# A change to a kernel

A Trainium2 kernel in Tile. Each change is traced through the code before it is run; then its result is given, and at the end why.

## The inputs

From the reference program:

~~~python
kernel_name = 'mk_adaln_d1_jaxref_r4_ee8f5a'
_drawn_inputs = setup_inputs
def setup_inputs(seed: int=0):
    np.random.seed(seed)
    _w = jnp.asarray
    def _L0_attn_setup():
        import jax, jax.numpy as jnp
        import numpy as np
        DIM = 256
        HEADS = 16
        HEAD_DIM = DIM // HEADS
        SCALE = float(HEAD_DIM ** (-0.25))
        ROPE_BASE = 10000.0
        def apply_rope(x):
            B, N, H, D = x.shape
            half = D // 2
            inv_freq = 1.0 / ROPE_BASE ** (jnp.arange(half, dtype=jnp.float32) / half)
            freqs = jnp.arange(N, dtype=jnp.float32)[:, None] * inv_freq[None, :]
            cos = jnp.cos(freqs)[None, :, None, :].astype(x.dtype)
            sin = jnp.sin(freqs)[None, :, None, :].astype(x.dtype)
            x1, x2 = (x[..., :half], x[..., half:])
            return jnp.concatenate([x1 * cos - x2 * sin, x1 * sin + x2 * cos], axis=-1)
        key = jax.random.key(seed)
        k1, k2, k3 = jax.random.split(key, 3)
        x = jax.random.normal(k1, (4, 1024, DIM), dtype=jnp.float32)
        w_qkv = jax.random.normal(k2, (DIM, 3 * DIM), dtype=jnp.float32) * 0.02
        w_out = jax.random.normal(k3, (DIM, DIM), dtype=jnp.float32) * 0.02
        return {'x': x, 'w_qkv': w_qkv, 'w_out': w_out}
    _L0_attn_in = _L0_attn_setup()
    def _L0_ffn_setup():
        import jax, jax.numpy as jnp
        import numpy as np
        B, S, D, H, E = (2, 512, 256, 1024, 8)
        key = jax.random.key(seed)
        k0, k1, k2, k3 = jax.random.split(key, 4)
        x = jax.random.normal(k0, (B, S, D), dtype=jnp.float32)
        router_w = jax.random.normal(k1, (E, D), dtype=jnp.float32) * 0.02
        w1 = jax.random.normal(k2, (E, D, H), dtype=jnp.float32) * 0.02
        w2 = jax.random.normal(k3, (E, H, D), dtype=jnp.float32) * 0.02
        return {'x': x, 'router_w': router_w, 'w1': w1, 'w2': w2}
    _L0_ffn_in = _L0_ffn_setup()
    _L0_c = _w((lambda *s: np.random.randn(*s).astype(np.float32) * 0.05)(8, 256))
    _L0_wmod = _w((lambda *s: np.random.randn(*s).astype(np.float32) * 0.05)(256, 6 * 256) * 256 ** (-0.5))
    _d = {'L0_attn_x': _L0_attn_in['x'], 'L0_attn_w_qkv': _L0_attn_in['w_qkv'], 'L0_attn_w_out': _L0_attn_in['w_out'], 'L0_ffn_router_w': _L0_ffn_in['router_w'], 'L0_ffn_w1': _L0_ffn_in['w1'], 'L0_ffn_w2': _L0_ffn_in['w2'], 'L0_c': _L0_c, 'L0_wmod': _L0_wmod}
    _x0 = _d['L0_attn_x']
    _d['L0_attn_x'] = jax.random.normal(jax.random.fold_in(jax.random.key(seed), 1), (8, 512, 256), dtype=_x0.dtype)
    del _x0
    return _d
def setup_inputs(seed=0):
    import zlib
    import numpy as np
    out = dict(_drawn_inputs(seed))
    spreads = {}
    factors = {'L0_attn_w_qkv': 8.0,
     'L0_attn_w_out': 8.0,
     'L0_ffn_router_w': 3.299,
     'L0_ffn_w1': 2.946,
     'L0_ffn_w2': 2.867,
     'L0_c': 2.839,
     'L0_wmod': 2.832}
    for name, (base, spread) in spreads.items():
        noise = np.random.default_rng([zlib.crc32(name.encode()), seed]).standard_normal(out[name].shape)
        drawn = base * np.exp(spread * noise) if base else spread * noise
        out[name] = jnp.asarray(drawn.astype(out[name].dtype))
    for name, factor in factors.items():
        out[name] = (out[name] * factor).astype(out[name].dtype)
    return out
~~~

## The kernel

This version passes the check below. Parts that the changes do not touch are left out, as marked.

~~~python
from contextlib import ExitStack
from heapq import heappop, heappush
import concourse.bass as bass
import concourse.tile as tile
from concourse import mybir
from concourse.bass import IndirectOffsetOnAxis, ds, ts
from concourse.masks import make_identity, make_upper_triangular
from concourse._compat import with_exitstack
F32 = mybir.dt.float32
I32 = mybir.dt.int32
AF = mybir.ActivationFunctionType
ALU = mybir.AluOpType
AX = mybir.AxisListType
PSUM = bass.MemoryType.PSUM
DRAM = bass.MemoryType.DRAM
P = 128
HEADS = 16
HD = 16
HALF = HD // 2
Q = 32
PAIR = 2 * HD
GH = P // HD
LN_EPS = 1e-5
FLOOR = 0.25
LARGE = 2.0**96
XS = 4
LEVEL = {
    "open": 0, "early": 0, "middle": 0, "late": 0, "rows": 0, "route": 0, "scatter": 0, "plan": 0
}
TAKE = [(1, 1), (5, 1), (3, 1), (2, 2), (2, 2), (2, 2), (4, 2), (0, 1)]
class Later:
    def __init__(self, tile_, shape, steps, part=None):
        self.tile, self.shape, self.steps, self.part = tile_, list(shape), steps, part
    def _then(self, shape, name, *args, **kw):
        return Later(self.tile, shape, self.steps + [(name, args, kw)], self.part)
    def of(self, part):
        return Later(self.tile, self.shape, self.steps, part)
    def __getitem__(self, index):
# ... lines 39 to 50 left out
    def rearrange(self, pattern, **sizes):
        def terms(side):
            out, group = [], None
            for w in side.replace("(", " ( ").replace(")", " ) ").split():
                if w == "(":
                    group = []
                elif w == ")":
                    out.append(group)
                    group = None
                elif group is not None:
                    group.append(w)
                else:
                    out.append([w])
            return out
        left, right = (terms(s) for s in pattern.split("->"))
        known = dict(sizes)
        for group, n in zip(left, self.shape):
            free = [w for w in group if w not in known]
            for w in group:
                n = n // known[w] if w in known else n
            if free:
                known[free[0]] = n
        shape = []
        for group in right:
            n = 1
            for w in group:
                n *= known[w]
            shape.append(n)
        return self._then(shape, "rearrange", pattern, **sizes)
    def unsqueeze(self, at):
        return self._then(self.shape[:at] + [1] + self.shape[at:], "unsqueeze", at)
    def to_broadcast(self, shape):
        return self._then(shape, "to_broadcast", shape)
    def bitcast(self, dtype):
        return self._then(self.shape, "bitcast", dtype)
    @property
    def free(self):
        n = 1
        for s in self.shape[1:]:
            n *= s
        return n
    def now(self):
        ap = self.tile.now()
        for name, args, kw in self.steps:
            ap = getattr(ap, name)(*args, **kw)
        return ap
def now(a):
    if isinstance(a, Later):
        return a.now()
    if isinstance(a, Place):
        return a.now()
    return a
class Place(Later):
    def __init__(self, pool, shape, dtype, tag, bufs, name):
        Later.__init__(self, self, shape, [])
        self.pool, self.dtype, self.tag, self.bufs, self.name = pool, dtype, tag, bufs, name
        self.ap, self.users, self.left, self.held = None, [], 0, False
        self.writes, self.reads = {}, {}
    def now(self):
        if self.ap is None:
            self.ap = self.pool.tile(
                self.shape, self.dtype, tag=self.tag, name=self.name, bufs=self.bufs
            )
        return self.ap
class Work:
    def __init__(self, at, engine, us, level, give):
        self.at, self.engine, self.us, self.level, self.give = at, engine, us, level, give
        self.behind, self.ahead, self.tiles = set(), [], []
        self.table, self.landing, self.bytes, self.indirect = None, 0.0, 0, False
        self.end = None
    def __lt__(self, other):
        return (self.level, self.at) < (other.level, other.at)
class Plan:
    SIGNAL = 0.2
    NEXT = {"DVE": 0.08, "ACT": 0.1}
    DRAIN = {"PE": 0.16}
    TABLE = 1.3
    RATE = 0.26
    def __init__(self, tc, before=None):
        self.tc, self.works, self.level, self.open = tc, [], 0, None
        self.before = set(before.works) if before else set()
    def tile(self, pool, shape, tag, name, bufs=1, dtype=F32):
        return Place(pool, shape, dtype, tag, bufs, name)
    def do(self, engine, us, give, r=(), w=(), after=(), landing=0.0, mb=0.0, table=None, hold=()):
        work = Work(len(self.works), engine, us, self.level, give)
        work.landing, work.bytes, work.table = landing, mb, table
        self.works.append(work)
        self._uses(work, r, w)
        for h in hold:
            self._use(work, h)
        work.behind |= {a for a in after if a is not None}
        return work
    def _use(self, work, tile_):
        if tile_ not in work.tiles:
            work.tiles.append(tile_)
            tile_.users.append(work)
# ... lines 147 to 167 left out
    def group(self, engine, us, hold=(), w=()):
        return Group(self, engine, us, hold, w)
    def call(self, engine, us, method, out, *args, table=None, **kw):
        reads = [a for a in list(args) + list(kw.values()) if isinstance(a, Later)]
        def give():
            return method(now(out), *[now(a) for a in args], **{k: now(a) for k, a in kw.items()})
        if self.open is not None:
            self.open.add(give, reads, [out])
            return None
        return self.do(engine, us, give, reads, [out], table=table)
    def run(self):
        for w in self.works:
            w.behind -= self.before
            w.waits = len(w.behind)
            for b in w.behind:
                b.ahead.append(w)
# ... lines 184 to 191 left out
        events, table, channel, order, clock = [], None, 0.0, [], 0.0
# ... lines 193 to 261 left out
        self.order = order
        return order
class Group:
    def __init__(self, plan, engine, us, hold, writes):
        self.plan, self.engine, self.us, self.hold = plan, engine, us, hold
        self.gives, self.reads, self.writes = [], [], list(writes)
    def add(self, give, reads, writes):
        self.gives.append(give)
        self.reads += reads
        self.writes += writes
    def __enter__(self):
        self.plan.open = self
        return self
    def __exit__(self, *_):
        self.plan.open = None
        self.work = self.plan.do(
            self.engine, self.us, lambda: [g() for g in self.gives],
            self.reads, self.writes, hold=self.hold,
        )
# ... lines 281 to 295 left out
):
    nc = tc.nc
    B, S, D = x.shape
    E, _, H = w1.shape
    NC = S // P
    KD = D // P
    NH = H // P
    TOK = B * S
    CAP = TOK + P
    ROW = 2 * D + 1 + E
    TID, CW, GATE = D, D + 1, D + 1 + E
# ... lines 307 to 312 left out
    NONE = E * CAP
    SINGLES = E
    PAIRS = (most - taken - SINGLES + 1) // 2
    NB = PAIRS + SINGLES
    FIRST = 2
    LAST = 5
    MORE = SINGLES // 2
    assert PAIRS >= FIRST + E + LAST
    NBMAX = NB
    cpool = ctx.enter_context(tc.tile_pool(name="const", bufs=1))
    wpool = ctx.enter_context(tc.tile_pool(name="experts", bufs=3))
    p1 = ctx.enter_context(tc.tile_pool(name="p1", bufs=1))
    p2 = ctx.enter_context(tc.tile_pool(name="p2", bufs=2))
    pb = ctx.enter_context(tc.tile_pool(name="pb", bufs=3))
    ps = ctx.enter_context(tc.tile_pool(name="ps", bufs=1, space=PSUM))
    dram = ctx.enter_context(tc.tile_pool(name="dram", bufs=1, space=DRAM))
    slots = dram.tile([NONE + 2 * P, ROW], F32, tag="slots", name="slots")
    acc = dram.tile([TOK + 2 * P, D], F32, tag="acc", name="acc")
    modd = dram.tile([B, 4 * D], F32, tag="modd", name="modd")
    SYNC = mybir.DependencyInfo(mybir.DependencyClass.Sync, mybir.DependencyReason.DATA)
    scattered = []
    gathered = []
    added = []
    copied = []
    def apart(inst, others, why):
        for o in others:
            tc.declare_no_dep(inst.ins, o.ins, reason=why)
    def behind(inst, others, why):
        for o in others:
            tc.add_manual_dep(inst.ins, o.ins.name, SYNC, reason=why)
    L = Plan(tc)
    between = cpool.tile([1, 1], F32, tag="between", name="between")
    def bank(name, tag, bufs):
        return L.tile(ps, [P, 512], tag, name, bufs)
    def late_bank(name):
        return bank(name, "late", 4)
    def early_bank(name):
        return bank(name, "early", 3)
    V, A, T, G = nc.vector, nc.scalar, nc.tensor, nc.gpsimd
    def dve(method, out_, *args, us=None, **kw):
        if us is None:
            us = 0.15 + 0.00104 * out_.free
        return L.call("DVE", us, method, out_, *args, **kw)
    def act(out_, in_, func, us=None, **kw):
        if us is None:
            us = 0.22 + 0.00075 * out_.free + (0.1 if "scale" in kw or "bias" in kw else 0.0)
        table = func if func in (AF.Exp, AF.Gelu) else None
        return L.call("ACT", us, A.activation, out_, in_, func, table=table, **kw)
    def pool(method, out_, *args, us=None, **kw):
        if us is None:
            us = 0.12 + 0.0024 * out_.free
        return L.call("POOL", us, method, out_, *args, **kw)
    def copy(out_, in_):
        return L.call("ACT", 0.22 + 0.00075 * out_.free, A.copy, out_, in_)
    def product(out_, a, b, **kw):
        L.call("PE", 0.0, T.matmul, out_, a, b, **kw)
    def turn(out_, in_):
        L.call("PE", 0.0, T.transpose, out_, in_, ident)
    L.level = -100
    cs = L.tile(cpool, [P, KD, B], "cs", "cs")
    wm = [L.tile(wpool, [P, 6 * D], "w1", f"wmod_{k}", 3) for k in range(KD)]
    wqkv = L.tile(cpool, [P, KD, 3 * D], "wqkv", "wqkv_sb")
    ropec, ropes = (L.tile(cpool, [P, NC, HD], f"rope{i}", f"rope{i}_sb") for i in "cs")
    wout = L.tile(cpool, [P, KD, D], "wout", "wout_sb")
    rw = L.tile(cpool, [P, KD, E], "rw", "rw_sb")
    xs = {}
    def load(view, source, mb, after=()):
        L.do(
            "SP", 0.45, lambda: nc.sync.dma_start(out=view.now(), in_=source), w=[view],
            after=after, landing=1.6, mb=mb,
        )
    def load_x(b, cc=None, after=()):
        if b not in xs:
            xs[b] = L.tile(p2, [P, NC, D], "x", f"x_{b}", XS)
        source = x[b].rearrange("(c p) d -> p c d", p=P)
        if cc is None:
            load(xs[b], source, 0.5, after)
        else:
            load(xs[b][:, cc, :].of(cc), source[:, cc, :], 0.125, after)
# ... lines 392 to 406 left out
    ident = cpool.tile([P, P], F32, tag="ident", name="ident")
    make_identity(nc, ident)
    causal = cpool.tile([P, P], F32, tag="causal", name="causal")
    make_upper_triangular(nc, causal, val=1.0, diag=True)
    earlier = cpool.tile([P, P], F32, tag="earlier", name="earlier")
    make_upper_triangular(nc, earlier, val=1.0, diag=False)
    ones = cpool.tile([P, P], F32, tag="ones", name="ones")
    nc.vector.memset(ones, 1.0)
    own = cpool.tile([P, GH, HD], F32, tag="own", name="own")
# ... lines 416 to 424 left out
    parity = cpool.tile([P, 2], F32, tag="parity", name="parity")
# ... lines 426 to 428 left out
    power = cpool.tile([P, NC], F32, tag="power", name="power")
    nc.vector.memset(power, -0.5)
    vzs = []
    for i in range(3):
        vz = L.tile(cpool, [P, HEADS // 2, 4, HD], f"vz{i}", f"vz{i}")
        nc.gpsimd.memset(vz.now(), 0.0)
        vzs.append(vz)
    least = cpool.tile([P, E, E], F32, tag="least", name="least")
    upto = cpool.tile([P, E, E], F32, tag="upto", name="upto")
# ... lines 438 to 444 left out
    def numbers(shape, pattern, base, step, name):
        t = cpool.tile(shape, F32, tag=name, name=name)
        nc.gpsimd.iota(
            t, pattern=pattern, base=base, channel_multiplier=step,
            allow_small_or_imprecise_dtypes=True,
        )
        return t
    first_slot = numbers([P, E], [[CAP, E]], 0, 0, "first_slot")
    first_slots = numbers([P, E], [[CAP, E]], 0, 1, "first_slots")
    which = numbers([P, 2, E], [[1, 2], [0, E]], 0, 0, "which")
# ... lines 455 to 458 left out
    zeros = cpool.tile([P, ROW], F32, tag="zeros", name="zeros")
    nc.vector.memset(zeros, 0.0)
    count = L.tile(cpool, [P, E], "count", "count")
    done = L.tile(cpool, [P, E], "done", "done")
    nc.vector.memset(count.now(), 0.0)
    nc.vector.memset(done.now(), 0.0)
    SA, CA = 0, 1
    rga, rsb, rcb, rgb = range(4)
    modT = L.tile(cpool, [P, 2, KD, B], "modT", "modT")
    modr = L.tile(cpool, [B, 4, D], "modr", "modr")
    def modulation():
# ... lines 470 to 481 left out
        L.level = 0
# ... lines 483 to 492 left out
        sgn, mag = (L.tile(p1, [B, 2, D], t, t) for t in ("sgn", "mag"))
# ... lines 494 to 499 left out
        modded = L.tile(dram, [1, 1], "modded", "modded")
# ... lines 501 to 506 left out
    def moments(xs_, n, name):
        mv = L.tile(p2, [P, n, 2], f"mv{n}", f"mv_{name}", 3)
        for c, x_ in enumerate(xs_):
            st = L.tile(p2, [P, 6], "st", f"st_{name}_{c}", 4)
            dve(V.bn_stats, st, x_, us=0.42)
            dve(V.bn_aggr, mv[:, c, :], st, us=0.17)
        pool(G.tensor_scalar_add, mv[:, :, 1], mv[:, :, 1], LN_EPS)
        pool(G.tensor_tensor, mv[:, :, 1], mv[:, :, 1], power[:, :n], us=0.4 + 0.18 * n, op=ALU.pow)
        return mv
    class Sequence:
        def __init__(self, b):
            self.b, self.x = b, xs[b]
            self.state = self.kv = self.ksum = None
            self.chunks = {}
        def chunk(self, c):
            return self.x[:, c, :].of(c)
    def open_(b, modded):
        q = Sequence(b)
        q.mv, q.nmr = [], []
        for cs_ in [[c] for c in range(NC)] if b == 0 else [list(range(NC))]:
            n = len(cs_)
            mv = moments([q.chunk(c) for c in cs_], n, f"a_{b}_{cs_[0]}")
            nmr = L.tile(p2, [P, n], f"nmr{n}", f"nmr_{b}_{cs_[0]}", 3)
# ... lines 530 to 533 left out
        q.mod = L.tile(p2, [P, 3, D], "mod", f"mod_{b}", 2)
# ... lines 535 to 542 left out
        q.wo = L.tile(p2, [P, KD, D], "wo", f"wo_{b}", 2)
# ... lines 544 to 547 left out
    def early(q, c):
        b, n = q.b, f"{q.b}_{c}"
        xn = L.tile(p2, [P, D], "xn", f"xn_{n}", 2)
        act(xn, q.chunk(c), AF.Identity, us=0.6, bias=q.nmr[c], scale=q.mv[c])
        tp = early_bank(f"tp_{n}")
        hT = L.tile(p2, [P, KD, P], "hT", f"hT_{n}", 2)
# ... lines 554 to 571 left out
        f = L.tile(p2, [P, 2 * D], "f", f"f_{n}", 4)
        t = L.tile(p2, [P, 2 * D], "t", f"t_{n}", 2)
# ... lines 574 to 594 left out
        dve(V.scalar_tensor_tensor, f, f, 0.0, t, op0=ALU.max, op1=ALU.add)
        q.chunks[c] = {"f": f, "vz": vz}
    def middle(q, c):
# ... lines 598 to 600 left out
        qk = L.tile(p2, [P, HEADS, HD], "qk", f"qk_{n}", 2)
# ... lines 602 to 607 left out
        den = L.tile(p2, [P, HEADS, 1], "den", f"den_{n}", 2)
        dve(V.tensor_reduce, den, qk, us=0.42, axis=AX.X, op=ALU.add)
        dve(V.tensor_scalar_max, den, den, 1e-6)
        dve(V.reciprocal, den, den, us=0.25)
# ... lines 612 to 614 left out
        elif c < NC - 1:
            nxt = L.tile(p2, [P, D], "ksum", f"ksum_{n}", 2)
# ... lines 617 to 619 left out
        qT = L.tile(p2, [P, KD, P], "qT", f"qT_{n}", 2)
        kT = L.tile(p2, [P, 2, KD, P], "kT", f"kT_{n}", 2)
# ... lines 622 to 631 left out
    def late(q, c):
# ... lines 633 to 635 left out
        sms = [L.tile(p2, [P, 4, P], "sm", f"sm_{n}_{r}", 4) for r in range(4)]
# ... lines 637 to 649 left out
        if c < NC - 1:
            st_ps = late_bank(f"st_ps_{n}")
            kv = L.tile(p2, [P, KD, PAIR], "kv", f"kv_{n}", 2)
# ... lines 653 to 666 left out
            nxt = L.tile(p2, [P, KD, 4, PAIR], "state", f"state_{n}", 2)
# ... lines 668 to 675 left out
        oT = L.tile(p2, [P, D], "oT", f"oT_{n}", 2)
# ... lines 677 to 703 left out
    def rows_of(q, c, modded):
        b, n = q.b, f"{q.b}_{c}"
        if c == 0:
            q.row = L.tile(p2, [P, NC, ROW], "row", f"row_{b}", 3)
            q.logits = L.tile(p2, [P, NC, E], "logits", f"logits_{b}", 2)
            L.do(
# ... lines 710 to 713 left out
                ),
                r=[modded], w=[q.row.of("gate")], landing=2.5, mb=0.5,
            )
        row = q.row[:, c, :D].of(c)
        mv = moments([q.chunk(c)], 1, f"f_{n}")
        dve(
# ... lines 720 to 727 left out
        rT = L.tile(p2, [P, KD, P], "rT", f"rT_{n}", 2)
        with L.group("PE", 0.23, hold=[rT]):
            for k in range(KD):
                turn(t_ps[:, ts(k, P)], row[:, ts(k, P)])
        copy(rT.rearrange("p k s -> p (k s)"), t_ps[:, :D])
        l_ps = late_bank(f"l_ps_{n}")
        with L.group("PE", 0.4):
            for k in range(KD):
                product(
                    l_ps[:, :E], rT[:, k, :], rw[:, k, :], start=(k == 0), stop=(k == KD - 1)
                )
        copy(q.logits[:, c, :].of(c), l_ps[:, :E])
    def route(q):
        b, row = q.b, q.row
        def small(shape, tag, dtype=F32):
            return L.tile(p1, shape, tag, f"{tag}_{b}", 1, dtype)
# ... lines 744 to 746 left out
        dve(V.tensor_reduce, red, l3, us=0.18, axis=AX.X, op=ALU.max)
        dve(V.tensor_sub, pr, l3, red.to_broadcast([P, NC, E]))
        act(pr, pr, AF.Exp)
        dve(V.tensor_reduce, red, pr, us=0.18, axis=AX.X, op=ALU.add)
# ... lines 751 to 755 left out
        gt = small([P, NC, E, E], "gt")
        rank = small([P, NC, E], "rank")
        mine = pr.unsqueeze(3).to_broadcast([P, NC, E, E])
        others = pr.unsqueeze(2).to_broadcast([P, NC, E, E])
        dve(V.tensor_sub, gt, others, mine)
        dve(
            V.tensor_tensor, gt, gt, least.unsqueeze(1).to_broadcast([P, NC, E, E]), op=ALU.is_gt
        )
        dve(V.tensor_reduce, rank, gt, us=0.42, axis=AX.X, op=ALU.add)
        dve(V.scalar_tensor_tensor, pr, rank, 2.0, pr, op0=ALU.is_lt, op1=ALU.mult)
        is_in = small([P, NC, E], "is_in")
        first = small([P, NC, 2, E], "first")
        dve(V.tensor_single_scalar, is_in, rank, 2.0, op=ALU.is_lt)
        at_ps = early_bank(f"at_ps_{b}")
        with L.group("PE", 1.05):
            product(
                at_ps[:, : NC * E], earlier, is_in.rearrange("p c e -> p (c e)"),
                start=True, stop=False, skip_group_check=True,
            )
            for c in range(NC):
                product(
                    at_ps[:, (c + 1) * E : (NC + 1) * E].rearrange("p (c e) -> p c e", e=E),
                    ones, is_in[:, c, :].unsqueeze(1).to_broadcast([P, NC - c, E]),
                    start=False, stop=(c == NC - 1), skip_group_check=True,
                )
        dve(V.tensor_reduce, red, pr, us=0.18, axis=AX.X, op=ALU.add)
        dve(V.tensor_scalar_add, red, red, 1e-9 * LARGE)
        dve(V.reciprocal, red, red)
        dve(V.tensor_mul, row[:, :, CW:GATE].of("cw"), pr, red.to_broadcast([P, NC, E]))
        L.do(
            "POOL", 0.15,
            lambda: G.iota(
                row.now()[:, :, TID:CW].bitcast(I32), pattern=[[P, NC], [0, 1]], base=b * S,
                channel_multiplier=1,
            ),
            w=[row.of("tid")],
        )
        dve(
            V.tensor_tensor, first, rank.unsqueeze(2).to_broadcast([P, NC, 2, E]),
            which.unsqueeze(1).to_broadcast([P, NC, 2, E]), op=ALU.is_equal,
        )
        begin = small([P, E], "begin")
        at = small([P, NC, E], "at")
        where = small([P, NC, 2], "where")
        slot = L.tile(p2, [P, NC, 2], "slot", f"slot_{b}", 2, I32)
        dve(V.tensor_add, begin, count, first_slot)
        dve(
            V.tensor_add, at, at_ps[:, : NC * E].rearrange("p (c e) -> p c e", e=E),
            begin.unsqueeze(1).to_broadcast([P, NC, E]),
        )
        dve(V.tensor_mul, first, first, at.unsqueeze(2).to_broadcast([P, NC, 2, E]))
        dve(V.tensor_reduce, where, first, us=0.21, axis=AX.X, op=ALU.add)
        dve(V.tensor_copy, slot, where)
        dve(V.tensor_add, count, count, at_ps[:, NC * E : (NC + 1) * E])
        q.scatters = []
        def scatter(c, j):
            s = nc.gpsimd.indirect_dma_start(
                out=slots, out_offset=IndirectOffsetOnAxis(ap=slot.now()[:, c, j : j + 1], axis=0),
                in_=row.now()[:, c, :], in_offset=None,
                bounds_check=NONE - 1, oob_is_err=False,
            )
            apart(s, scattered + cleared, "a slot is of one pair of token and expert")
            apart(s, gathered, "blocks that are read are full by then")
            scattered.append(s)
        L.level += LEVEL["scatter"]
        for c in range(NC):
            for j in range(2):
                q.scatters.append(
                    L.do(
                        "POOL", 1.29, lambda c=c, j=j: scatter(c, j), r=[slot, row], landing=2.0,
                        mb=0.27,
                    )
                )
                q.scatters[-1].indirect = True
    def spans(small, n, tag):
        sums = small([P, E, E], "sums")
        end, begin = small([P, E], f"end{tag}"), small([P, E], f"begin{tag}")
        dve(V.tensor_mul, sums, upto, n.unsqueeze(1).to_broadcast([P, E, E]))
        dve(V.tensor_reduce, end, sums, us=0.21, axis=AX.X, op=ALU.add)
        dve(V.tensor_sub, begin, end, n)
        return begin, end
    def within(small, i_th, begin, end, out_):
        nb = out_.shape[1]
        past = small([P, nb, E], "past")
        i_th = i_th.to_broadcast([P, nb, E])
        dve(
            V.tensor_tensor, past, end.unsqueeze(1).to_broadcast([P, nb, E]), i_th, op=ALU.is_le
        )
        dve(
            V.tensor_tensor, out_, begin.unsqueeze(1).to_broadcast([P, nb, E]), i_th, op=ALU.is_le
        )
        dve(V.tensor_sub, out_, out_, past)
    def of_expert(small, mask, values, out_):
        nb = mask.shape[1]
        part = small([P, nb, E], "part")
        dve(V.tensor_mul, part, mask, values.unsqueeze(1).to_broadcast([P, nb, E]))
        dve(V.tensor_reduce, out_, part, us=0.2, axis=AX.X, op=ALU.add)
    class Block:
        def __init__(self, name, nt, i, is_of, expert_i, slot, seen):
            self.n, self.nt, self.i = name, nt, i
            self.is_of, self.expert_i, self.slot, self.seen = is_of, expert_i, slot, seen
            self.held, self.at_end = None, False
    def small_of(b):
        def small(shape, tag, dtype=F32):
            return L.tile(p1, shape, f"plan_{tag}_{shape[1]}", f"plan_{tag}_{b}", 1, dtype)
        return small
    def whole_numbers(small, values, shift, tag, add=0.0):
        i_ = small(values.shape, f"{tag}_i", I32)
        out_ = small(values.shape, tag)
        dve(V.tensor_scalar_add, i_, values, add)
        dve(V.tensor_single_scalar, i_, i_, shift, op=ALU.arith_shift_right)
        dve(V.tensor_copy, out_, i_)
        return out_
    def places(small, b, nb, is_of, at, pool_bufs):
        expert = small([P, nb, 1], "expert")
        of_expert(small, is_of, nth[:, :E], expert)
        expert_i = L.tile(pb, [P, nb, 1], f"expert_i_{nb}", f"expert_i_{b}", pool_bufs, I32)
        dve(V.tensor_copy, expert_i, expert)
        slot_f = small([P, nb, 1], "slot_f")
        dve(V.scalar_tensor_tensor, slot_f, expert, float(CAP), at, op0=ALU.mult, op1=ALU.add)
        return expert_i, slot_f
    def plan(b, scatters):
        (nb, units), small = TAKE[b], small_of(b)
# ... lines 879 to 886 left out
        is_of = L.tile(pb, [P, nb, E], f"is_of_{nb}", f"is_of_{b}", 3)
# ... lines 888 to 890 left out
        dve(V.scalar_tensor_tensor, at, i_th, float(units), at, op0=ALU.mult, op1=ALU.add)
        dve(V.tensor_scalar_mul, at, at, float(P))
        expert_i, slot_f = places(small, b, nb, is_of, at, 3)
        slot = L.tile(pb, [P, nb, 1], f"from_slot_{nb}", f"from_slot_{b}", 3, I32)
# ... lines 895 to 897 left out
        dve(V.scalar_tensor_tensor, done, begun, float(units), done, op0=ALU.mult, op1=ALU.add)
# ... lines 899 to 902 left out
    def plan_rest(scatters):
        small = small_of(B)
# ... lines 905 to 909 left out
        dve(V.scalar_tensor_tensor, part, pairs, 0.5, odd, op0=ALU.is_gt, op1=ALU.is_gt)
# ... lines 911 to 916 left out
        dve(V.scalar_tensor_tensor, tail, full, 2.0, done, op0=ALU.mult, op1=ALU.add)
        dve(V.scalar_tensor_tensor, base, begin_f, -2.0, done, op0=ALU.mult, op1=ALU.add)
        is_of = L.tile(pb, [P, NB, E], "is_of_rest", "is_of_rest", 1)
# ... lines 920 to 942 left out
        over = small([P, SINGLES, 1], "over")
# ... lines 944 to 952 left out
        dve(V.tensor_single_scalar, over, over, 0.0, op=ALU.is_ge)
        dve(V.tensor_mul, is_of[:, st], is_of[:, st], over.to_broadcast([P, SINGLES, E]))
        of_expert(small, is_of, base, at)
        one = small([P, NB, 1], "one")
        dve(V.tensor_reduce, one, is_of, us=0.25, axis=AX.X, op=ALU.add)
        dve(V.scalar_tensor_tensor, full_th, full_th, 2.0, half, op0=ALU.mult, op1=ALU.add)
# ... lines 959 to 965 left out
        held = L.tile(pb, [P, NB, 1], "held", "held", 1)
        of_expert(small, is_of, count, held)
        dve(V.tensor_sub, held, held, at)
        dve(V.tensor_reduce, one, is_of, us=0.25, axis=AX.X, op=ALU.add)
        dve(V.scalar_tensor_tensor, slot_f, slot_f, -float(NONE), one, op0=ALU.add, op1=ALU.mult)
        slot = L.tile(pb, [P, NB, 1], "slot_rest", "slot_rest", 1, I32)
# ... lines 972 to 975 left out
        def zero(e):
            z = nc.gpsimd.indirect_dma_start(
                out=slots, out_offset=IndirectOffsetOnAxis(ap=ends_i.now()[:, e : e + 1], axis=0),
                in_=zeros, in_offset=None, bounds_check=NONE - 1, oob_is_err=False,
            )
            apart(z, scattered + cleared + zeroed, "no token comes there, nor other zeros")
            apart(z, gathered, "full units end before")
            zeroed.append(z)
            return z
# ... lines 985 to 998 left out
        more_i = L.tile(pb, [P, 1], "more_i", "more_i", 1, I32)
# ... lines 1000 to 1010 left out
        def __init__(self):
            self.todo, self.fetched, self.turned, self.pending, self.ending = [], [], [], None, None
            self.k = 0
            self.adds = []
            self.copies = None
    X = Expert()
    TOP = -50
    def fetch(block):
        n, nt = block.n, block.nt
        L.level = TOP
        w1_sb = L.tile(wpool, [P, KD, H], "w1", f"w1_{n}", 3)
        w2_sb = L.tile(wpool, [P, NH, D], "w2", f"w2_{n}", 3)
        sx = L.tile(pb, [P, 8, KD, Q], "sx", f"sx_{n}", 3)
        r = L.tile(pb, [P, 2, ROW - D], "r", f"r_{n}", 3)
        reg = {}
        def weights1():
            reg["e"] = nc.sync.value_load(block.expert_i.now(), min_val=0, max_val=E - 1)
            parts = w1[ds(reg["e"], 1)].rearrange("o (q k c) h -> k (o q) c h", k=KD, c=Q)
            for k in range(KD):
                nc.sync.dma_start(out=w1_sb.now()[:, k, :], in_=parts[k])
        def weights2():
            nc.sync.dma_start(
                out=w2_sb.now(), in_=w2[ds(reg["e"], 1)].rearrange("o (n p) d -> p (o n) d", p=P)
            )
        def rows():
            at = nc.sync.value_load(block.slot.now(), min_val=0, max_val=NONE)
            rows_ = slots[ds(at, nt * P), :]
            needed = [g for w in block.seen for g in w.given]
            parts = [
                (
# ... lines 1041 to 1046 left out
            for out_, in_ in parts:
                got = nc.sync.dma_start(out=out_, in_=in_)
                behind(got, needed, "the rows of a block come before it")
                apart(got, [s for s in scattered if s not in needed], "those are of later blocks")
                gathered.append(got)
        L.do("SP", 0.6, weights1, r=[block.expert_i], w=[w1_sb], landing=2.0, mb=1.0)
        L.do("SP", 0.4, weights2, r=[block.expert_i], w=[w2_sb], landing=2.0, mb=1.0)
        L.do("SP", 1.0, rows, r=[block.slot], w=[sx, r], after=block.seen, landing=2.0, mb=0.35 * nt)
        return block, w1_sb, w2_sb, sx, r
    def turn_rows(fetched):
        block, w1_sb, w2_sb, sx, r = fetched
        n, nt = block.n, block.nt
        L.level = TOP
        rest = block.held is not None
        xT = L.tile(pb, [P, KD, 2 * P], "xT", f"xT_{n}", 2)
        dve(
# ... lines 1063 to 1065 left out
        cw = L.tile(pb, [P, 2, 1], "cw", f"cw_{n}", 3)
        cwe = L.tile(pb, [P, 2, E], "cwe", f"cwe_{n}", 3)
        dve(
            V.tensor_mul, cwe[:, :nt], r[:, :nt, CW - D : GATE - D],
            block.is_of.unsqueeze(1).to_broadcast([P, nt, E]),
        )
        dve(V.tensor_reduce, cw[:, :nt], cwe[:, :nt], us=0.17, axis=AX.X, op=ALU.add)
        to = L.tile(pb, [P, 2], "to", f"to_{n}", 3, I32)
        dve(V.tensor_copy, to[:, :nt], r[:, :nt, TID - D].bitcast(I32))
        if rest:
            empty = L.tile(pb, [P, 2], "empty", f"empty_{n}", 3, I32)
            instead = L.tile(pb, [P, 2], "instead", f"instead_{n}", 3, I32)
            dve(
                V.tensor_tensor, empty[:, :nt], block.held[:, block.i, :].to_broadcast([P, nt]),
                place[:, :nt], op=ALU.is_le,
            )
            fits = block.at_end and nt == 2
            dve(V.tensor_copy, instead[:, :nt], (place if fits else beyond)[:, :nt])
            L.call(
                "DVE", 0.17,
                lambda o, m, d: V.copy_predicated(out=o, mask=m, data=d),
                to[:, :nt], empty[:, :nt], instead[:, :nt],
            )
        return block, w1_sb, w2_sb, xT, cw, to, r
    def second(y_ps, w2_sb, nt, group, n_groups, each, g, level):
        L.level = level
        with L.group("PE", 0.433 * each * nt):
            for t in range(nt):
                for i in range(each):
                    product(
                        y_ps[:, ts(t, D)], g[:, i * nt * P + t * P : i * nt * P + (t + 1) * P],
                        w2_sb[:, each * group + i, :],
                        start=(group == 0 and i == 0 and t == 0),
                        stop=(group == n_groups - 1 and i == each - 1), skip_group_check=True,
                    )
    def finish(block, cw, to, r, y_ps):
        n, nt = block.n, block.nt
        L.level = TOP
        y = L.tile(pb, [P, 2, D], "y", f"y_{n}", 2)
        for t in range(nt):
            dve(
                V.scalar_tensor_tensor, y[:, t, :].of(t), y_ps[:, ts(t, D)], cw[:, t, :],
                r[:, t, GATE - D :], us=0.48, op0=ALU.mult, op1=ALU.mult,
            )
        if block.at_end and X.copies is None:
            def give(b):
                s = nc.sync.dma_start(out=out[b], in_=acc[ts(b, S), :])
                behind(s, added, "the sums are complete up to here")
                copied.append(s)
            X.copies = [
                L.do("SP", 0.5, lambda b=b: give(b), after=X.adds, landing=3.0, mb=0.5)
                for b in range(B)
            ]
        after = X.adds[-2:] + X.stores[-1:] + (X.copies or [])
        def add():
            halves = []
            for t in range(nt):
                if t:
                    nc.gpsimd.memset(between, 0.0)
                s = nc.gpsimd.indirect_dma_start(
                    out=out.rearrange("b s d -> (b s) d") if block.at_end else acc,
                    out_offset=IndirectOffsetOnAxis(ap=to.now()[:, t : t + 1], axis=0),
                    in_=y.now()[:, t, :], in_offset=None, compute_op=ALU.add,
                    bounds_check=TOK - 1 if block.at_end else TOK + 2 * P - 1,
                    oob_is_err=nt == 2 or not block.at_end,
                )
                apart(s, halves, "a token comes to an expert once")
                behind(s, added[-1:], "one addition to a token after the other")
                if block.at_end:
                    behind(s, copied, "and after the sums so far")
                halves.append(s)
            added.extend(halves)
        X.adds.append(
            L.do("POOL", 1.85 * nt, add, r=[to, y], after=after, landing=2.0, mb=0.13 * nt)
        )
        X.adds[-1].indirect = True
    X.stores = []
    def experts(blocks):
        X.todo += blocks
        while len(X.fetched) < 2 and X.todo:
            X.fetched.append(fetch(X.todo.pop(0)))
        while X.fetched or X.turned:
            if not X.turned:
                X.turned.append(turn_rows(X.fetched.pop(0)))
            block, w1_sb, w2_sb, xT, cw, to, r = X.turned.pop(0)
            nt, n = block.nt, block.n
            w = nt * P
            each = 4 // nt
            groups = NH // each
            level = 1000 + X.k
            X.k += 1
            rest = block.held is not None
            y_ps = bank(f"y_ps_{n}", "y", 1)
            for j in range(groups):
                L.level = level
                h_ps = late_bank(f"h_ps_{n}_{j}") if rest else early_bank(f"h_ps_{n}_{j}")
                g = L.tile(pb, [P, 4 * P], "g", f"g_{n}_{j}", 3)
                with L.group("PE", 0.2165 * each * KD * nt, hold=[g]):
                    for i in range(each):
                        for k in range(KD):
                            product(
                                h_ps[:, i * w : (i + 1) * w], w1_sb[:, k, ts(each * j + i, P)],
                                xT[:, k, :w], start=(k == 0), stop=(k == KD - 1),
                            )
                L.level = TOP
                act(g, h_ps, AF.Gelu, us=0.6)
                if X.pending is not None:
                    second(*X.pending)
                if X.ending is not None and j == 0:
                    finish(*X.ending)
                    X.ending = None
                X.pending = (y_ps, w2_sb, nt, j, groups, each, g, level)
                if j == 0 and X.todo:
                    X.fetched.append(fetch(X.todo.pop(0)))
                if j == groups - 2 and X.fetched:
                    X.turned.append(turn_rows(X.fetched.pop(0)))
            X.ending = (block, cw, to, r, y_ps)
    modded, modded_ = modulation()
    cleared = []
    def clear(rows):
        cleared.append(nc.sync.dma_start(out=rows, in_=zeros[:, : rows.shape[1]]))
    L.level = 1
    for i in range(2):
        for t, at in ((acc, TOK), (slots, NONE)):
            L.do(
                "SP", 0.5, lambda t=t, at=at, i=i: clear(t[at + i * P : at + (i + 1) * P, :]),
                after=[modded_], landing=3.0, mb=0.2,
            )
    seqs = {}
    for b in range(B):
        if b not in xs:
            L.level = 4 * b - 12
            load_x(b, after=[X.stores[b - XS]] if b >= XS else ())
        L.level = 4 * b + LEVEL["open"]
        q = seqs[b] = open_(b, modded)
        for c in range(NC):
            for part, does in (("early", early), ("middle", middle), ("late", late)):
                L.level = 4 * b + c + LEVEL[part]
                does(q, c)
            L.level = 4 * b + c + LEVEL["rows"]
            rows_of(q, c, modded)
        def store(b=b, q=q):
            s = nc.sync.dma_start(
                out=acc[ts(b, S), :].rearrange("(c p) d -> p c d", p=P), in_=q.x.now()
            )
            apart(s, added, "those are of earlier sequences")
        L.level = 4 * b + 3 + LEVEL["route"]
        X.stores.append(L.do("SP", 0.5, store, r=[q.x], landing=3.0, mb=0.5))
        route(q)
        if TAKE[b][0]:
            L.level = 4 * b + 3 + LEVEL["plan"]
            blocks = plan(b, q.scatters)
            experts(blocks)
    L.level = 4 * B
    blocks, others, more_i = plan_rest(q.scatters)
    def all_of(blocks):
        experts(blocks)
        second(*X.pending)
        finish(*X.ending)
        X.pending = X.ending = None
    def give_out():
        L.run()
        indirect = False
        for w in L.order:
            if w.engine == "POOL":
                if indirect and w.indirect:
                    nc.gpsimd.memset(between, 0.0)
                indirect = w.indirect
            given = w.give()
            w.given = [g for g in (given if isinstance(given, list) else [given]) if g is not None]
    all_of(blocks)
    engines = {q.engine for q in (nc.tensor, nc.vector, nc.scalar, nc.sync, nc.gpsimd)}
    with tc.manual_schedule(engines=engines):
        give_out()
        any_more = nc.values_load(more_i.now()[:1, :1], min_val=0, max_val=SINGLES)
        L = Plan(tc, L)
        with tc.If(any_more > 0):
            all_of(others)
            give_out()
_OUTS = [((8, 512, 256), "float32")]
def kernel(**inputs):
# ... lines 1247 to 1268 left out
    }
    nc = _bacc.Bacc("TRN2", target_bir_lowering=False, num_devices=1)
    arrays, args = {}, []
    for name, a in given.items():
        a = _np.ascontiguousarray(a)
        arrays[f"in_{name}_dram"] = a
        args.append(nc.dram_tensor(f"in_{name}_dram", a.shape, _mybir.dt.from_np(a.dtype), kind="ExternalInput").ap())
    for i, (shape, dtype) in enumerate(_OUTS):
        dt = _mybir.dt.from_np(_np.dtype(dtype))
        args.append(nc.dram_tensor(f"out_{i}_dram", shape, dt, kind="ExternalOutput").ap())
# ... lines 1279 to 1284 left out
~~~

## The check

Each version is built for the chip and then run in the instruction-level simulator with its race detector on. The run must end, and the outputs must be finite and agree with the reference within bounds. A version can fail by a data race, a semaphore race, a deadlock, NaN or inf, wrong values, a read of memory that it has not written, or a refusal by the build. The simulator fills memory that was never written with NaN and refuses most reads of bytes that still belong to an earlier tile. Tile gives a tile its slot at its first write; tiles of one tag take their slots in the order in which the code first writes them, while other ready work may be reordered; a deadlock over slots is found when the kernel is built.

## Change 1, to the kernel above

~~~diff
--- before.py
+++ after.py
@@ -766,18 +766,20 @@
         is_in = small([P, NC, E], "is_in")
         first = small([P, NC, 2, E], "first")
         dve(V.tensor_single_scalar, is_in, rank, 2.0, op=ALU.is_lt)
+        up_to = small([P, NC, E], "up_to")
+        dve(V.tensor_single_scalar, up_to, rank, 2.0, op=ALU.is_lt)
+        for c in range(1, NC):
+            dve(V.tensor_add, up_to[:, c, :], up_to[:, c - 1, :], up_to[:, c, :])
         at_ps = early_bank(f"at_ps_{b}")
-        with L.group("PE", 1.05):
+        with L.group("PE", 0.45):
             product(
                 at_ps[:, : NC * E], earlier, is_in.rearrange("p c e -> p (c e)"),
                 start=True, stop=False, skip_group_check=True,
             )
-            for c in range(NC):
-                product(
-                    at_ps[:, (c + 1) * E : (NC + 1) * E].rearrange("p (c e) -> p c e", e=E),
-                    ones, is_in[:, c, :].unsqueeze(1).to_broadcast([P, NC - c, E]),
-                    start=False, stop=(c == NC - 1), skip_group_check=True,
-                )
+            product(
+                at_ps[:, E : (NC + 1) * E], ones, up_to.rearrange("p c e -> p (c e)"),
+                start=False, stop=True, skip_group_check=True,
+            )
         dve(V.tensor_reduce, red, pr, us=0.18, axis=AX.X, op=ALU.add)
         dve(V.tensor_scalar_add, red, red, 1e-9 * LARGE)
         dve(V.reciprocal, red, red)
@@ -817,6 +819,7 @@
             apart(s, scattered + cleared, "a slot is of one pair of token and expert")
             apart(s, gathered, "blocks that are read are full by then")
             scattered.append(s)
+            return s
         L.level += LEVEL["scatter"]
         for c in range(NC):
             for j in range(2):
@@ -1087,24 +1090,26 @@
                 to[:, :nt], empty[:, :nt], instead[:, :nt],
             )
         return block, w1_sb, w2_sb, xT, cw, to, r
-    def second(y_ps, w2_sb, nt, group, n_groups, each, g, level):
+    def second(y_ps, w2_sb, nt, group, n_groups, each, g, level, apart_=False):
         L.level = level
-        with L.group("PE", 0.433 * each * nt):
-            for t in range(nt):
-                for i in range(each):
-                    product(
-                        y_ps[:, ts(t, D)], g[:, i * nt * P + t * P : i * nt * P + (t + 1) * P],
-                        w2_sb[:, each * group + i, :],
-                        start=(group == 0 and i == 0 and t == 0),
-                        stop=(group == n_groups - 1 and i == each - 1), skip_group_check=True,
-                    )
-    def finish(block, cw, to, r, y_ps):
+        for halves in [[t] for t in range(nt)] if apart_ else [range(nt)]:
+            with L.group("PE", 0.433 * each * len(halves)):
+                for t in halves:
+                    for i in range(each):
+                        product(
+                            y_ps[:, ts(t, D)].of(t),
+                            g[:, i * nt * P + t * P : i * nt * P + (t + 1) * P],
+                            w2_sb[:, each * group + i, :],
+                            start=(group == 0 and i == 0 and t == 0),
+                            stop=(group == n_groups - 1 and i == each - 1), skip_group_check=True,
+                        )
+    def finish(block, cw, to, r, y_ps, apart_=False):
         n, nt = block.n, block.nt
         L.level = TOP
         y = L.tile(pb, [P, 2, D], "y", f"y_{n}", 2)
         for t in range(nt):
             dve(
-                V.scalar_tensor_tensor, y[:, t, :].of(t), y_ps[:, ts(t, D)], cw[:, t, :],
+                V.scalar_tensor_tensor, y[:, t, :].of(t), y_ps[:, ts(t, D)].of(t), cw[:, t, :],
                 r[:, t, GATE - D :], us=0.48, op0=ALU.mult, op1=ALU.mult,
             )
         if block.at_end and X.copies is None:
@@ -1117,9 +1122,10 @@
                 for b in range(B)
             ]
         after = X.adds[-2:] + X.stores[-1:] + (X.copies or [])
-        def add():
-            halves = []
-            for t in range(nt):
+        halves = []
+        def add(which):
+            made = []
+            for t in which:
                 if t:
                     nc.gpsimd.memset(between, 0.0)
                 s = nc.gpsimd.indirect_dma_start(
@@ -1130,15 +1136,28 @@
                     oob_is_err=nt == 2 or not block.at_end,
                 )
                 apart(s, halves, "a token comes to an expert once")
-                behind(s, added[-1:], "one addition to a token after the other")
+                behind(s, before_, "one addition to a token after the other")
                 if block.at_end:
                     behind(s, copied, "and after the sums so far")
                 halves.append(s)
-            added.extend(halves)
-        X.adds.append(
-            L.do("POOL", 1.85 * nt, add, r=[to, y], after=after, landing=2.0, mb=0.13 * nt)
-        )
-        X.adds[-1].indirect = True
+                made.append(s)
+            if which[-1] == nt - 1:
+                added.extend(halves)
+            return made
+        before_ = []
+        def add_first(which):
+            before_.extend(added[-1:])
+            return add(which)
+        for which in [[t] for t in range(nt)] if apart_ else [range(nt)]:
+            first = which[0] == 0
+            X.adds.append(
+                L.do(
+                    "POOL", 1.85 * len(which), lambda w=which, f=first: (add_first if f else add)(w),
+                    r=[to] + [y[:, t, :].of(t) for t in which], after=after if first else (),
+                    landing=2.0, mb=0.13 * len(which),
+                )
+            )
+            X.adds[-1].indirect = first
     X.stores = []
     def experts(blocks):
         X.todo += blocks
@@ -1220,8 +1239,8 @@
     blocks, others, more_i = plan_rest(q.scatters)
     def all_of(blocks):
         experts(blocks)
-        second(*X.pending)
-        finish(*X.ending)
+        second(*X.pending, apart_=True)
+        finish(*X.ending, apart_=True)
         X.pending = X.ending = None
     def give_out():
         L.run()
~~~

### Trace

1. The diff, hunk by hunk.
- `route`: adds the SBUF tile `up_to` [128, 4, 8] fp32 (pool `p1`, tag `up_to`, one slot), a running sum over chunks on VectorE; four broadcast matmuls into `at_ps` (PSUM tag `early`) become one.
- `scatter`: now ends in `return s`, which fills `w.given`.
- `second`: `y_ps` (PSUM tag `y`, one slot) is named by part `.of(t)`; with `apart_` each half is its own PE group.
- `finish`, read: `y_ps[:, ts(t, D)].of(t)`.
- `finish`, adds: `halves` moves out of `add`; `before_` replaces `added[-1:]`; `add` returns its DMAs; with `apart_` each half is its own POOL work; `indirect = first`.
- `all_of`: passes `apart_=True` for the last block.

2. Who writes `up_to` before it is read? S = 512, so NC = 4, E = 8. `tensor_single_scalar, up_to, rank, 2.0, op=ALU.is_lt` writes all 32 columns. Trips: c=1 adds chunk 0 into chunk 1; c=2 adds chunk 1 into 2; c=3 adds chunk 2 into 3. Each output coincides exactly with its second input, and the first input lies in the 8 columns before it. Both inputs start at partition 0 in SBUF. Every access names the whole Place with no part, as the printed chain `pr`, `red` does; the instructions are emitted in a Tile context, which tracks read-after-write per tile. The tile costs 128 bytes per partition.

3. Do the `at_ps` values stay the same? Old: block j (columns 8j..8j+7) received the column sums of `is_in` for every c < j. New: the output is columns 8..39, shape [128, 32], and the moving operand is [128, 32]; block c+1 receives the column sum of `up_to[:, c]`, which is the sum over chunks 0..c. The two agree; block 4 is the total added to `count`. Entries are at most 4, sums at most 512, exact in fp32.

4. Written-bits in `at_ps`. The Trainium skill, "PSUM — Partial Sum Buffer", states that a first matmul clears the bits of the whole bank on the 32-partition quadrants it writes, and that a later one adds where a bit is set and overwrites where it is clear. The `start=True` product writes columns 0..31 on 128 partitions. The second product adds on 8..31 and overwrites 32..39. It mixes both in one instruction, as old trip c=0 did over the same columns 8..39; the element-wise rule covers it. Column 32..39 gets its full value in that one write.

5. What does `return s` change? `give_out` sets `w.given = [g for g in (given if isinstance(given, list) else [given]) if g is not None]`. Before, scatter works gave an empty list, so `needed` in `rows` held no scatter, `behind(got, needed, ...)` added no edge to one, and `apart(got, [s for s in scattered if s not in needed], ...)` released the gather from all of them. Now each scatter in `block.seen` is waited on and is no longer declared apart. Can this close a cycle? `rows` is planned with `after=block.seen`, so those works are emitted earlier; the edge points backwards in emission order. A scatter reads `slot` and `row`, both from `route` and `rows_of` of its sequence, not from the gather. The change tightens order. How `seen` is built is in lines left out of `plan` and `plan_rest`.

6. Can the halves of `y_ps` swap so that the clearing matmul comes late? Only `group == 0 and i == 0 and t == 0` starts. For nt=2: each=2, groups=4; for nt=1: each=4, groups=2. In `experts`, `second` for group j is called inside trip j+1, and `act(g, h_ps, ...)` lies between; each non-split group names parts 0 and 1 together, so group j+1 writes the parts group j wrote. The split call in `all_of` is the pending last group (3 of 4), where `start` is false. Its halves add into columns 0..255 and 256..511, whose bits were set by group 0; either order gives the same sums. How parts are ordered is in `_uses`, left out; the printed code uses `.of` for the same purpose on `y` and `row`.

7. PSUM bank conflict? After the split, `finish` may read half 0 on VectorE while TensorE writes half 1 of the same 2 KiB bank. The same skill page calls this a collision, even on disjoint columns. `.of(t)` only alters the plan's emission order: `now()` replays `steps` and ignores `part`. No `declare_no_dep` names these instructions, so Tile still sees both accesses on the one tile `y_ps` and serialises two engines on one bank within a tensor. The emitted order decides who waits; each wait points to an earlier-emitted instruction, so no cycle forms. The next block's `y_ps` reuses the single slot only after this tile's accessors finish.

8. Non-split adds. `which = range(nt)`, `first` true, `add_first` captures `added[-1:]` at give time. The old code extended `added` only after the loop, so both halves saw the same element; `before_` holds it. `which[-1] == nt - 1` holds and `added` is extended. `r` names the parts of `y` that were written. `after` is computed before the append. Returned DMAs reach `given`, which `rows` reads only for `block.seen`.

9. Split adds, nt=2. Work [1] has `after=()` and reads `to` and `y` part 1. If it were emitted before work [0], `before_` would be empty and its accumulating DMA would lack the edge to the previous addition; the Trainium skill, "DMA: Bandwidth & Descriptors", warns that overlapping accumulates lose writes. Two facts bear on it. First, `apart(s, halves, ...)` is the only release of this DMA among additions, so its dependence on earlier writers of `out` is left to Tile's tracking. Second, which of the two goes first is decided in `run`, left out; both have level TOP, [0] has the lower `at`, and part 1 of `y` is produced last. In order [0], [1], `before_` is filled and `behind(s, copied, ...)` applies to both. In order [1], [0], `copied` could be short and `added` would miss half 0; that order needs [0] held by `after` beyond half 1's VectorE write, a full block of matmuls after the previous add was ready.

10. Neighbours on GpSimd. `indirect = False` for work [1] skips the memset in `give_out`, but `if t: nc.gpsimd.memset(between, 0.0)` emits one for t=1. After [1] no separator precedes a following indirect work; next come `values_load` and the `tc.If` block, where `give_out` resets `indirect = False` anyway. In that block `X.adds[-2:]` are the two halves, removed by `w.behind -= self.before`, and `added[-1:]` is half 1; half 0 lies outside the discretely scheduled block and is not declared apart from later additions.

11. Weighing. Values are unchanged, no new read precedes its write, and the scatter edge adds order. The riskiest access is the half-1 addition with `after=()`; it is closed by `behind(s, before_, ...)` in the expected order and by `apart(s, halves, ...)` being its only release. A race stays possible only under the reversed order. A pass is forecast.

Verdict before the run: it passes the check (chance of passing: 77 in 100).

### Result

The version passed the check.

## Why change 1 passed

A near version failed with a data race:

~~~text
RaceCondition: Single-core race (core 0)
READ(slots_75) without proper synchronization with prior op WRITE(slots_75) that updates DMASW1_49 to 32, but this READ only waited on DMASW1_49 >= 16. Both are SDMA packets (numbered per (queue, engine) ring, over the whole run, in the order their producers registered them): prior is packet #9 on SWDGE queue 0 (qPoolDynamic) engine 0; current is packets on HWDGE queue of SP (qSPDynamicHW) engines 0,1,2,3,4,5,6,7,8,9,10,11,12,13,14,15 (#55 on engine 0): different DMA queues, and nothing but a waited semaphore orders packets across queues. Remedy: wait the earlier DMA's semaphore before issuing [cut]
[cut]
~~~

From that version to this one:

~~~diff
--- before.py
+++ after.py
@@ -820,4 +820,5 @@
             apart(s, gathered, "blocks that are read are full by then")
             scattered.append(s)
+            return s
         L.level += LEVEL["scatter"]
         for c in range(NC):
~~~

The weakest place is the gather in `rows`, an SP-queue DMA reading `slots` that GpSimd's indirect scatters write. It waits through `behind(got, needed, ...)`, with `needed = [g for w in block.seen for g in w.given]`, and is released from all other scatters by `apart(got, [s for s in scattered if s not in needed], ...)`. `give_out` fills `given` from the work's return value, so `return s` puts a scatter into `needed`. Without it the gather is declared independent of every scatter; `after=block.seen` orders only the plan.

The near version's message fits: READ(slots_75) on qSPDynamicHW waited for DMASW1_49 >= 16, while the WRITE on qPoolDynamic raises it to 32, one DMA short. In the printed code only `scatter` and `zero` write `slots` from GpSimd, and the one line that differs between the two versions concerns scatters alone, so the writer is a scatter.

The message and the Trainium skill, "DMA: Bandwidth & Descriptors", agree on the rule: a DMA reading what another wrote must wait for that one's completion semaphore.

The original kernel also lacked `return s` and passed. No printed line protects the gather there; likely waits made for other reasons covered it, and the altered plan (per sequence one `tensor_single_scalar` and three `tensor_add` added, new costs, split works) moved them. The original with only `return s` added: not run. Neither pass settles anything about the chip.

The trace in hindsight. Step 5 decided it: it traced `return s` through `given` into `needed`, but took it as mere tightening. Step 11 ranked the half-1 addition as riskiest, whereas the near run shows the gather failing once that line is absent.

Steps 5 and 6 rested on left-out lines (`seen`, `_uses`); steps 9 and 10 guessed the order from `run`; steps 7 and 9 relied on Tile's tracking. The result settles that this schedule reports no deadlock and no addition race. The printed code still gives half 1 `after=()`; step 9's reversed order, with `before_` empty, is not run.

To carry over. Where dependence lists are built from return values and everything outside the list is declared independent, check that each producer DMA's function returns its instruction. Repeat that check for DMA reads of DMA-written memory whenever an edit changes planned costs or emission order, since an earlier pass may have rested on incidental waits.
